# A change to a kernel

A Trainium2 kernel in raw Bass. Each change is traced through the code before it is run; then its result is given, and at the end why.

## The inputs

The reference program's inputs, by name, type and shape:

~~~text
L0_attn_x: float32 [16, 256, 256]
L0_attn_Wq: float32 [2048, 256]
L0_attn_Wk: float32 [512, 256]
L0_attn_Wv: float32 [512, 256]
L0_attn_Wo: float32 [256, 2048]
L0_attn_qn_w: float32 [128]
L0_attn_kn_w: float32 [128]
L0_ffn_gate_w: float32 [256, 768]
L0_ffn_up_w: float32 [256, 768]
L0_ffn_down_w: float32 [768, 256]
L0_ffn_gate_scale: float32 [768]
L0_ffn_up_scale: float32 [768]
L0_ffn_down_scale: float32 [256]
~~~

## The kernel

This version passes the check below. Parts that the changes do not touch are left out, as marked.

~~~python
from contextlib import ExitStack
import numpy as np
import concourse.bass as bass
from concourse import mybir
ALU = mybir.AluOpType
ACT = mybir.ActivationFunctionType
F32 = mybir.dt.float32
F32R = mybir.dt.float32r
BF16 = mybir.dt.bfloat16
I32 = mybir.dt.int32
P = 128
BATCH, T, D = 16, 256, 256
HEADS, KV, DH = 16, 4, 128
GROUP = HEADS // KV
WINDOW = 64
I = 768
KC = D // P
M = I // P
SUB = BATCH * T // P
QKV = (HEADS + 2 * KV) * DH
LN_EPS = 1e-5
RMS_EPS = 1e-6
MASKED = -1e30
X_SLICES = 8
F8_MIN_NORMAL = 2.0 ** -6
F8_MAGIC = 1.5 * 2.0 ** 20
F8_OVER = float(np.float32(2.0 ** 119 * 512 / 464))
class Phase:
    def __init__(self, nc, stack, semaphores, prefix):
        self.nc, self.stack, self.semaphores, self.prefix = nc, stack, semaphores, prefix
    def sb(self, name, shape, dt):
        return self.stack.enter_context(self.nc.sbuf_tensor(self.prefix + name, shape, dt))
    def ps(self, name, shape=(P, 512), dt=F32):
        return self.stack.enter_context(self.nc.psum_tensor(self.prefix + name, list(shape), dt))
    def sem(self, name):
        return self.semaphores.enter_context(self.nc.semaphore(self.prefix + name))
def stand(eng):
    eng.nop(nofuse=True)
# ... lines 39 to 42 left out
    return last
def three(w_hi, w_lo, x_hi, x_lo):
    return [(w_hi, x_hi), (w_hi, x_lo), (w_lo, x_hi)]
def weights_phase(nc, semaphores, dram, keep):
    with ExitStack() as stack:
        ph = Phase(nc, stack, semaphores, "w_")
        raw8 = ph.sb("raw8", [P, M, 3 * D], F32)
        magic = ph.sb("magic", [P, 2, 3 * D], F32)
        q8 = ph.sb("q8", [P, 2, 3 * D], F32)
        over = ph.sb("over", [P, 2, 3 * D], F32)
        raw_scale = ph.sb("raw_scale", [P, 2, M], F32)
        down_s = ph.sb("down_s", [P, D], F32)
        wrow = ph.sb("wrow", [P, 2, DH], F32)
        rope_raw = ph.sb("rope_raw", [P, 2, 2, DH], F32)
        ffn_loaded = [ph.sem(f"ffn_loaded{m}") for m in range(M)]
        rows_loaded = ph.sem("rows_loaded")
        exponent = ph.sem("exponent")
        magic_ready = ph.sem("magic_ready")
        added = ph.sem("added")
        rounded = ph.sem("rounded")
        over_ready = ph.sem("over_ready")
        f8_ready = ph.sem("f8_ready")
        small = ph.sem("small")
        one_plus = ph.sem("one_plus")
        with nc.Block() as block:
            @block.sync
            def _(sp):
                gate = dram["gate_w"].rearrange("(k p) (m i) -> m p k i", p=P, i=P)
                up = dram["up_w"].rearrange("(k p) (m i) -> m p k i", p=P, i=P)
                down = dram["down_w"].rearrange("(m p) d -> m p d", p=P)
                for m in range(M):
                    three_w = raw8[:, m, :].rearrange("p (a k i) -> p a k i", a=3, k=KC)
                    sp.dma_start(three_w[:, 0], gate[m]).then_inc(ffn_loaded[m], 16)
                    sp.dma_start(three_w[:, 1], up[m]).then_inc(ffn_loaded[m], 16)
                    sp.dma_start(raw8[:, m, 2 * D:], down[m]).then_inc(ffn_loaded[m], 16)
                for t in range(2):
                    sp.wait_ge(keep.x_loaded[t], 16)
                sp.wait_ge(rows_loaded, 16 * 9)
            @block.scalar
            def _(act):
                x_in = dram["x"].rearrange("b (t p) d -> p (b t) d", p=P)
                n = SUB // X_SLICES
                for s in range(2):
                    act.dma_start(keep.x[:, s * n:(s + 1) * n, :], x_in[:, s * n:(s + 1) * n, :]).then_inc(keep.x_loaded[s], 16)
                act.dma_start(raw_scale[:, 0, :], dram["gate_s"]).then_inc(rows_loaded, 16)
                act.dma_start(raw_scale[:, 1, :], dram["up_s"]).then_inc(rows_loaded, 16)
                act.dma_start(down_s[:, :], dram["down_s"].partition_broadcast(P)).then_inc(rows_loaded, 16)
                act.dma_start(wrow[:, 0, :], dram["qn"].partition_broadcast(P)).then_inc(rows_loaded, 16)
                act.dma_start(wrow[:, 1, :], dram["kn"].partition_broadcast(P)).then_inc(rows_loaded, 16)
                act.dma_start(rope_raw[:, 0], dram["cos"].rearrange("(t p) d -> p t d", p=P)).then_inc(rows_loaded, 16)
                act.dma_start(rope_raw[:, 1], dram["sin"].rearrange("(t p) d -> p t d", p=P)).then_inc(rows_loaded, 16)
                act.dma_start(keep.ident[:, :], dram["ident"]).then_inc(rows_loaded, 16)
                act.dma_start(keep.mask[:, :], dram["mask"]).then_inc(rows_loaded, 16)
                for s in range(2, X_SLICES):
                    act.dma_start(keep.x[:, s * n:(s + 1) * n, :], x_in[:, s * n:(s + 1) * n, :]).then_inc(keep.x_loaded[s], 16)
            @block.gpsimd
            def _(pool):
                for m in range(M):
                    q, nan = q8[:, m % 2, :], over[:, m % 2, :]
                    pool.wait_ge(rounded, m + 1)
                    if m >= 2:
                        pool.wait_ge(f8_ready, m - 1)
                    pool.tensor_scalar(nan, q, F8_OVER, 0.0, ALU.mult, ALU.mult).then_inc(over_ready, 1)
                    pool.wait_ge(over_ready, m + 1)
                    pool.tensor_tensor(keep.w8[:, m, :], q, nan, ALU.add).then_inc(f8_ready, 1)
            @block.vector
            def _(dve):
                for m in range(M):
                    w, mg, q = raw8[:, m, :], magic[:, m % 2, :], q8[:, m % 2, :]
                    dve.wait_ge(ffn_loaded[m], 16 * 3)
                    if m >= 2:
                        dve.wait_ge(rounded, m - 1)
                    dve.tensor_scalar(mg.bitcast(I32), w.bitcast(I32), 0x7F800000, None, ALU.bitwise_and).then_inc(exponent, 1)
                    dve.wait_ge(exponent, m + 1)
                    dve.tensor_scalar(mg, mg, F8_MIN_NORMAL, F8_MAGIC, ALU.max, ALU.mult).then_inc(magic_ready, 1)
                    dve.wait_ge(magic_ready, m + 1)
                    dve.tensor_tensor(w, w, mg, ALU.add).then_inc(added, 1)
                    dve.wait_ge(added, m + 1)
                    if m >= 2:
                        dve.wait_ge(f8_ready, m - 1)
                    dve.tensor_tensor(q, w, mg, ALU.subtract).then_inc(rounded, 1)
                dve.wait_ge(rows_loaded, 16 * 9)
                dve.tensor_scalar(keep.gate_half[:, :], raw_scale[:, 0, :], 0.5, None, ALU.mult).then_inc(small, 1)
                dve.scalar_tensor_tensor(keep.gate_up[:, :], raw_scale[:, 0, :], 0.5, raw_scale[:, 1, :], ALU.mult, ALU.mult).then_inc(small, 1)
                dve.tensor_scalar(keep.down_half[:, :], down_s[:, :], 0.5, None, ALU.mult).then_inc(small, 1)
                dve.tensor_scalar(wrow[:, :, :], wrow[:, :, :], 1.0, None, ALU.add).then_inc(one_plus, 1)
                dve.wait_ge(one_plus, 1)
                for n in range(2):
                    w = wrow[:, n, :]
                    swapped = w.rearrange("p (s d) -> p s d", s=2)[:, ::-1, :]
                    for t in range(2):
                        dve.tensor_tensor(keep.rope[:, n, 0, t, :], rope_raw[:, 0, t, :], w, ALU.mult).then_inc(small, 1)
                        dve.tensor_tensor(keep.rope[:, n, 1, t, :].rearrange("p (s d) -> p s d", s=2),
                                          rope_raw[:, 1, t, :].rearrange("p (s d) -> p s d", s=2), swapped, ALU.mult).then_inc(small, 1)
def ffn_phase(nc, semaphores, keep, prefix, dram=None, out_dram=None):
    TILE = 512
    SUBS = TILE // P
    TILES = BATCH * T // TILE
    GU_AHEAD = 3
    SPLIT = 4
    CH = 512
    RAW = 4
    PER_TILE = (KC * QKV + HEADS * D) // CH // 4
    with ExitStack() as stack:
        ph = Phase(nc, stack, semaphores, prefix)
        w8 = ph.sb("w8", [P, M, 3 * D], F32R)
        stats = ph.sb("stats", [P, SUBS, 6], F32)
# ... lines 150 to 163 left out
        if dram:
            raw = ph.sb("raw", [P, RAW, CH], F32)
            raw_loaded = [ph.sem(f"raw_loaded{k}") for k in range(RAW)]
            raw_hi = ph.sem("raw_hi")
            raw_split = ph.sem("raw_split")
        def chunks():
            wqkv = dram["wqkv_t"].rearrange("(k p) n -> p k n", p=P)
            wo = dram["wo_t"].rearrange("(h p) n -> p h n", p=P)
            found = []
            for k in range(KC):
                for c in range(QKV // CH):
                    at = slice(c * CH, (c + 1) * CH)
                    found.append((wqkv[:, k, at], keep.wqkv_hi[:, k, at], keep.wqkv_lo[:, k, at]))
            for c in range(HEADS * D // CH):
                at = slice(c * CH, (c + 1) * CH)
                heads = slice(c * CH // D, (c + 1) * CH // D)
                found.append((wo[:, heads, :], keep.wo_hi[:, at], keep.wo_lo[:, at]))
            return found
        gate = [ph.ps(f"gate{k}") for k in range(2)]
        up = [ph.ps(f"up{k}") for k in range(2)]
        turn = [ph.ps(f"turn{k}") for k in range(KC)]
        acc = [ph.ps(f"acc{k}") for k in range(2)]
        w8_ready = ph.sem("w8_ready")
# ... lines 187 to 208 left out
        def wait(eng, sem, value):
            if not isinstance(value, int) or value > 0:
                eng.wait_ge(sem, value)
        def h_place(t, parity, m):
            return (parity * M + m) % SPLIT
        def chunk_at(t, m):
            outside = [0, 1, TILES - 2, TILES - 1]
            if dram and isinstance(t, int) and m < PER_TILE:
                return outside.index(t) * PER_TILE + m
            return None
        def pairs(eng, tile):
            tile(0, 0, 0, 2)
            tile(1, 1, 1, 2)
            with eng.Fori(1, TILES // 2 - 1) as pair:
                tile(2 * pair, 0, 2, 2)
                tile(2 * pair + 1, 1, 2, 2)
            tile(TILES - 2, 0, 2, 1)
            tile(TILES - 1, 1, 2, 0)
        def x_of(t):
            return keep.x[:, bass.ds(t * SUBS, SUBS), :]
        with nc.Block() as block:
            @block.tensor
            def _(pe):
                def turn_y(t):
                    pe.wait_ge(y_ready, SUBS * (t + 1))
                    wait(pe, yt_ready, KC * t)
                    for k in range(KC):
                        for s in range(SUBS):
                            last = pe.transpose(turn[k][:, s * P:(s + 1) * P], y[:, s, k * P:(k + 1) * P], keep.ident[:, :])
                        last.then_inc(turned, 1)
                def gate_up(t, parity, m):
                    step = t * M + m
                    if m == 0:
                        pe.wait_ge(yt_ready, KC * (t + 1))
                    wait(pe, gate_used, step - 1)
                    for a, (bank, ready) in enumerate(((gate[m % 2], gate_ready), (up[m % 2], up_ready))):
                        if a:
                            wait(pe, h_ready, step - 1)
                        parts = []
                        for k in range(KC):
                            w = w8[:, m, a * D + k * P:a * D + (k + 1) * P]
                            parts += [(w, yt_hi[:, parity, k, :]), (w, yt_lo[:, parity, k, :])]
                        product(pe, bank[:, :], parts).then_inc(ready, 1)
                def down(t, parity, m):
                    step = t * M + m
                    pe.wait_ge(h_split, step + 1)
                    place = h_place(t, parity, m)
                    if m == 0:
                        wait(pe, acc_used, 2 * t)
                    w = w8[:, m, 2 * D:]
                    for s in range(SUBS):
                        at = slice(s * P, (s + 1) * P)
                        out = acc[s // 2][:, (s % 2) * D:(s % 2 + 1) * D]
                        last = product(pe, out, [(h_hi[:, place, at], w), (h_lo[:, place, at], w)],
                                       start=(m == 0 and s % 2 == 0), stop=(m == M - 1))
                    last.then_inc(down_done, 1)
                def tile(t, parity, before, after):
                    for m in range(M):
                        if m + GU_AHEAD < M:
                            gate_up(t, parity, m + GU_AHEAD)
                        elif after:
                            gate_up(t + 1, 1 - parity, m + GU_AHEAD - M)
                        down(t, parity, m)
                        if m == 0 and after:
                            turn_y(t + 1)
                turn_y(0)
                pe.wait_ge(w8_ready, 2)
                for m in range(GU_AHEAD):
                    gate_up(0, 0, m)
                pairs(pe, tile)
            @block.scalar
            def _(act):
                def normalise(t, subs):
                    act.wait_ge(nmr_ready, t + 1)
                    wait(act, turned, KC * t)
                    for s in subs:
                        act.activation(y[:, s, :], keep.x[:, bass.ds(t * SUBS + s, 1), :].rearrange("p a d -> p (a d)"), ACT.Identity,
                                       bias=nmr[:, s:s + 1], scale=rstd[:, s:s + 1]).then_inc(y_ready, 1)
                def yt_high(t, parity):
                    for k in range(KC):
                        act.wait_ge(turned, KC * t + k + 1)
                        if k == 0:
                            wait(act, up_ready, M * (t - 1))
                        act.activation(yt_hi[:, parity, k, :], turn[k][:, :], ACT.Copy).then_inc(yt_hi_ready, 1)
                def tanh(t, m):
                    step = t * M + m
                    act.wait_ge(gate_ready, step + 1)
                    wait(act, gate_used, step - 1)
                    act.activation(th[:, m % 2, :], gate[m % 2][:, :], ACT.Tanh, scale=keep.gate_half[:, m:m + 1]).then_inc(th_ready, 1)
                def tile(t, parity, before, after):
                    for m in range(M):
                        step = t * M + m
                        if m + 1 < M:
                            tanh(t, m + 1)
                        elif after:
                            tanh(t + 1, 0)
                        act.wait_ge(h_ready, step + 1)
                        wait(act, down_done, step - SPLIT + 1)
                        act.activation(h_hi[:, h_place(t, parity, m), :], h[:, m % 2, :], ACT.Copy).then_inc(h_hi_ready, 1)
                        n = chunk_at(t, m)
                        if n is not None:
                            act.wait_ge(raw_loaded[n % RAW], 16 * (n // RAW + 1))
                            act.activation(chunks()[n][1], raw[:, n % RAW, :], ACT.Copy).then_inc(raw_hi, 1)
                        if m == 2 and after:
                            yt_high(t + 1, 1 - parity)
                        if m in (4, 5) and after == 2:
                            normalise(t + 2, range(2 * (m - 4), 2 * (m - 3)))
                act.activation(w8[:, 0:M // 2, :], keep.w8[:, 0:M // 2, :], ACT.Copy).then_inc(w8_ready, 1)
                normalise(0, range(SUBS))
                yt_high(0, 0)
                normalise(1, range(SUBS))
                tanh(0, 0)
                pairs(act, tile)
            @block.vector
            def _(dve):
                def statistics(t):
                    wait(dve, nmr_ready, t)
                    if dram and isinstance(t, int) and t < 4:
                        for part in range(t, t + 1 if t < 3 else X_SLICES):
                            dve.wait_ge(keep.x_loaded[part], 16)
                    for s in range(SUBS):
                        dve.bn_stats(stats[:, s, :], keep.x[:, bass.ds(t * SUBS + s, 1), :].rearrange("p a d -> p (a d)")).then_inc(stats_done, 1)
                    for s in range(SUBS):
                        dve.wait_ge(stats_done, SUBS * t + s + 1)
                        stand(dve)
                        dve.bn_aggr(mv[:, s, :], stats[:, s, :]).then_inc(mv_ready, 1)
                def yt_low(t, parity):
                    for k in range(KC):
                        dve.wait_ge(yt_hi_ready, KC * t + k + 1)
                        dve.tensor_tensor(yt_lo[:, parity, k, :], turn[k][:, :], yt_hi[:, parity, k, :].bitcast(F32), ALU.subtract).then_inc(yt_ready, 1)
                def scale_sums(t):
                    dve.wait_ge(down_done, M * (t + 1))
                    wait(dve, x_done, 2 * t)
                    for k in range(2):
                        scale = keep.down_half[:, None, :].broadcast_to([P, 2, D])
                        dve.tensor_tensor(scaled[:, k, :].rearrange("p (s d) -> p s d", d=D), acc[k][:, :].rearrange("p (s d) -> p s d", d=D),
                                          scale, ALU.mult).then_inc(acc_used, 1)
                def tile(t, parity, before, after):
                    for m in range(M):
                        step = t * M + m
                        dve.wait_ge(th_ready, step + 1)
                        dve.scalar_tensor_tensor(gated[:, m % 2, :], th[:, m % 2, :], 1.0, gate[m % 2][:, :], ALU.add, ALU.mult).then_inc(gate_used, 1)
                        dve.wait_ge(up_ready, step + 1)
                        dve.wait_ge(gate_used, step + 1)
                        wait(dve, h_split, step - 1)
                        dve.scalar_tensor_tensor(h[:, m % 2, :], up[m % 2][:, :], keep.gate_up[:, m:m + 1], gated[:, m % 2, :], ALU.mult, ALU.mult).then_inc(h_ready, 1)
                        if m == 1 and before:
                            scale_sums(t - 1)
                        if m == 2 and after:
                            yt_low(t + 1, 1 - parity)
                        if m == 0 and after == 2:
                            statistics(t + 2)
                        n = chunk_at(t, m)
                        if n is not None:
                            hi, lo = chunks()[n][1:]
                            dve.wait_ge(raw_hi, n + 1)
                            dve.tensor_tensor(lo, raw[:, n % RAW, :], hi.bitcast(F32), ALU.subtract).then_inc(raw_split, 1)
                dve.tensor_copy(w8[:, M // 2:, :], keep.w8[:, M // 2:, :]).then_inc(w8_ready, 1)
                statistics(0)
                statistics(1)
                yt_low(0, 0)
                pairs(dve, tile)
                scale_sums(TILES - 1)
            @block.gpsimd
            def _(pool):
                def rstd_of(t):
                    pool.wait_ge(mv_ready, SUBS * (t + 1))
                    wait(pool, y_ready, SUBS * t)
                    stand(pool)
                    pool.tensor_scalar(var[:, :], mv[:, :, 1], 1.0, LN_EPS, ALU.mult, ALU.add).then_inc(var_ready, 1)
                    pool.wait_ge(var_ready, t + 1)
                    pool.tensor_tensor(rstd[:, :], var[:, :], power[:, :], ALU.pow).then_inc(rstd_ready, 1)
                    pool.wait_ge(rstd_ready, t + 1)
                    pool.tensor_tensor(nmr[:, :], mv[:, :, 0], rstd[:, :], ALU.mult).then_inc(mr_ready, 1)
                    pool.wait_ge(mr_ready, t + 1)
                    stand(pool)
                    pool.tensor_scalar(nmr[:, :], nmr[:, :], -1.0, 1.0, ALU.mult, ALU.mult).then_inc(nmr_ready, 1)
                def add_to_x(t, k):
                    pool.wait_ge(acc_used, 2 * t + k + 1)
                    at = keep.x[:, bass.ds(t * SUBS + 2 * k, 2), :].rearrange("p s d -> p (s d)")
                    pool.tensor_tensor(at, at, scaled[:, k, :], ALU.add).then_inc(x_done, 1)
                def tile(t, parity, before, after):
                    for m in range(M):
                        step = t * M + m
                        pool.wait_ge(h_hi_ready, step + 1)
                        place = h_place(t, parity, m)
                        pool.tensor_tensor(h_lo[:, place, :], h[:, m % 2, :], h_hi[:, place, :].bitcast(F32), ALU.subtract).then_inc(h_split, 1)
                        if m in (1, 2) and before:
                            add_to_x(t - 1, m - 1)
                        if m == 3 and after == 2:
                            rstd_of(t + 2)
                pool.memset(power[:, :], -0.5).then_inc(power_set, 1)
                pool.wait_ge(power_set, 1)
                rstd_of(0)
                rstd_of(1)
                pairs(pool, tile)
                add_to_x(TILES - 1, 0)
                add_to_x(TILES - 1, 1)
            @block.sync
            def _(sp):
                if dram:
                    for n, (src, _hi, _lo) in enumerate(chunks()):
                        if n >= RAW:
                            sp.wait_ge(raw_split, n - RAW + 1)
                        place = raw[:, n % RAW, :]
                        if n >= KC * QKV // CH:
                            place = place.rearrange("p (h n) -> p h n", n=D)
                        sp.dma_start(place, src).then_inc(raw_loaded[n % RAW], 16)
                if out_dram is not None:
                    view = out_dram.rearrange("b (t p) d -> p (b t) d", p=P)
                    with sp.Fori(0, TILES) as t:
                        sp.wait_ge(x_done, 2 * t + 2)
                        sp.dma_start(view[:, bass.ds(t * SUBS, SUBS), :], x_of(t)).then_inc(stored, 16)
                    sp.wait_ge(stored, 16 * TILES)
RING = 7
def stages(b, g):
# ... lines 425 to 439 left out
BEFORE = [("Y", KV - 2, 0), ("K", KV - 2, 0), ("K", KV - 2, 1)] + [(what, KV - 1, t) for what in "JTQ" for t in range(2)]
FIRST, STEADY, LAST, AFTER = (fills_of_batch(b) for b in (0, 1, BATCH - 1, BATCH))
assert len(STEADY) % RING == 0 and FIRST[-RING:] == STEADY[-RING:]
class Fills:
    def __init__(self, b):
        self.b = b
        at = b if isinstance(b, int) else 1
# ... lines 447 to 449 left out
        self.start = {-1: 0, 0: len(BEFORE), BATCH: steady + len(LAST)}.get(at, steady)
    def bank(self, what, g, part):
        return (self.start + self.own.index((what, g, part))) % RING
    def contents_before(self, what, g, part):
        n = self.own.index((what, g, part)) - RING
        if n >= 0:
            return self.own[n], self.b
        return (self.former[n], self.b - 1) if self.former else None
def attention_phase(nc, semaphores, keep):
    QB = T // P
    SPAN = [P, P + WINDOW]
    SPANS = sum(SPAN)
    BLOCKS = 3
    HW = GROUP * P
    K_AT, V_AT = HEADS * DH, (HEADS + KV) * DH
    with ExitStack() as stack:
        ph = Phase(nc, stack, semaphores, "a_")
        stats = ph.sb("stats", [P, QB, 6], F32)
        mv = ph.sb("mv", [P, QB, 2], F32)
# ... lines 469 to 553 left out
        def wait(eng, sem, value):
            if not isinstance(value, int) or value > 0:
                eng.wait_ge(sem, value)
        def batches(eng, slot):
            def batch(b):
                for g in range(KV):
                    slot(b, g)
# ... lines 561 to 566 left out
        def x_sub(b, t):
            return keep.x[:, bass.ds(b * QB + t, 1), :].rearrange("p a d -> p (a d)")
        def by_head(ap):
            return ap.rearrange("p (h d) -> p h d", h=GROUP)
        def halves(ap):
            return ap.rearrange("p (h s d) -> p h s d", h=GROUP, s=2)
        with nc.Block() as block:
# ... lines 574 to 592 left out
                def turn_y(f):
                    b = f.b + 1
                    bank = begin(f, "Y", KV - 2, 0)
                    pe.wait_ge(y_ready, QB * (b + 1))
                    for k in range(KC):
                        for t in range(QB):
                            last = pe.transpose(bank[:, k * T + t * P:k * T + (t + 1) * P], y[:, t, k * P:(k + 1) * P], keep.ident[:, :])
                    last.then_inc(y_turned, 1)
# ... lines 601 to 715 left out
                def normalise(b):
                    act.wait_ge(nmr_ready, b + 1)
                    wait(act, y_turned, b)
                    for t in range(QB):
                        act.activation(y[:, t, :], x_sub(b, t), ACT.Identity, bias=nmr[:, t:t + 1], scale=rstd[:, t:t + 1]).then_inc(y_ready, 1)
# ... lines 721 to 828 left out
                def statistics(b):
                    wait(dve, nmr_ready, b)
                    for t in range(QB):
                        dve.bn_stats(stats[:, t, :], x_sub(b, t)).then_inc(stats_done, 1)
                    for t in range(QB):
                        dve.wait_ge(stats_done, QB * b + t + 1)
                        stand(dve)
                        dve.bn_aggr(mv[:, t, :], stats[:, t, :]).then_inc(mv_ready, 1)
# ... lines 837 to 874 left out
                def low(dst, hi, src, done):
                    dve.tensor_tensor(dst, src, hi.bitcast(F32), ALU.subtract).then_inc(done, 1)
                def low_y(f):
                    dve.wait_ge(yt_hi_ready, f.b + 2)
                    low(yt_lo[:, :, :], yt_hi[:, :, :], ring[f.bank("Y", KV - 2, 0)][:, :].rearrange("p (k t) -> p k t", k=KC), yt_ready)
# ... lines 880 to 955 left out
            def _(pool):
                def rstd_of(b):
                    pool.wait_ge(mv_ready, QB * (b + 1))
                    wait(pool, y_ready, QB * b)
                    stand(pool)
                    pool.tensor_scalar(var[:, :], mv[:, :, 1], 1.0, LN_EPS, ALU.mult, ALU.add).then_inc(var_ready, 1)
                    pool.wait_ge(var_ready, b + 1)
                    pool.tensor_tensor(rstd[:, :], var[:, :], power[:, 0, 0:QB], ALU.pow).then_inc(rstd_ready, 1)
                    pool.wait_ge(rstd_ready, b + 1)
                    pool.tensor_tensor(nmr[:, :], mv[:, :, 0], rstd[:, :], ALU.mult).then_inc(mr_ready, 1)
                    pool.wait_ge(mr_ready, b + 1)
                    stand(pool)
                    pool.tensor_scalar(nmr[:, :], nmr[:, :], -1.0, 1.0, ALU.mult, ALU.mult).then_inc(nmr_ready, 1)
                def add_k(b, t):
                    pool.wait_ge(k_sin_done, QB * b + t + 1)
                    pool.tensor_tensor(k_cos[:, t, :], k_cos[:, t, :], k_sin[:, t, :], ALU.add).then_inc(k_added, 1)
                def rs_of_k(b):
                    pool.wait_ge(k_squared, GROUP * QB * (b + 1))
                    stand(pool)
                    pool.tensor_scalar(k_ms[:, :, :], k_ss[:, :, :], 1.0 / DH, RMS_EPS, ALU.mult, ALU.add).then_inc(k_ms_ready, 1)
                    pool.wait_ge(k_ms_ready, b + 1)
                    pool.tensor_tensor(k_rs[:, :, :], k_ms[:, :, :], power[:, :, :], ALU.pow).then_inc(k_rs_ready, 1)
                def scale_k(b, t):
                    pool.wait_ge(k_rs_ready, b + 1)
                    pool.wait_ge(k_added, QB * b + t + 1)
                    pool.tensor_tensor(by_head(k_cos[:, t, :]), by_head(k_cos[:, t, :]), k_rs[:, t, :, None].broadcast_to([P, KV, DH]), ALU.mult).then_inc(k_normed, 1)
                def add_q(n, t):
                    pool.wait_ge(q_sin_done, QB * n + t + 1)
                    pool.tensor_tensor(q_cos[:, t, :], q_cos[:, t, :], q_sin[:, t, :], ALU.add).then_inc(q_added, 1)
                def norm_q(n, parity):
                    pool.wait_ge(q_squared, GROUP * QB * (n + 1))
                    stand(pool)
                    pool.tensor_scalar(q_ms[:, :, :], q_ss[:, :, :], 1.0, DH * RMS_EPS, ALU.mult, ALU.add).then_inc(q_ms_ready, 1)
                    pool.wait_ge(q_ms_ready, n + 1)
                    wait(pool, exp_done, QB * GROUP * (n - 1))
                    pool.tensor_tensor(q_rs[:, parity, :, :], q_ms[:, :, :], power[:, :, :], ALU.pow).then_inc(q_rs_ready, 1)
                def scale_probs(n, heads):
                    for h in heads:
                        pool.wait_ge(inverse_ready, GROUP * n + h + 1)
                        stand(pool)
                        for t in range(QB):
                            to = BLOCKS * P if t else P
                            at = prob[:, h, to - SPAN[t]:to]
                            pool.tensor_scalar(at, at, inverse[:, h, t:t + 1], 1.0, ALU.mult, ALU.mult).then_inc(prob_ready, 1)
                def slot(b, g):
                    f = Fills(b)
# ... lines 1002 to 1036 left out
class Kept:
    def __init__(self, nc, stack):
        def sb(name, shape, dt):
            return stack.enter_context(nc.sbuf_tensor(name, shape, dt))
        self.x = sb("x", [P, SUB, D], F32)
        self.x_loaded = [stack.enter_context(nc.semaphore(f"x_loaded{s}")) for s in range(X_SLICES)]
        self.wqkv_hi = sb("wqkv_hi", [P, KC, QKV], F32R)
        self.wqkv_lo = sb("wqkv_lo", [P, KC, QKV], F32R)
        self.wo_hi = sb("wo_hi", [P, HEADS * D], F32R)
        self.wo_lo = sb("wo_lo", [P, HEADS * D], F32R)
        self.w8 = sb("w8", [P, M, 3 * D], BF16)
        self.gate_half = sb("gate_half", [P, M], F32)
        self.gate_up = sb("gate_up", [P, M], F32)
        self.down_half = sb("down_half", [P, D], F32)
        self.rope = sb("rope", [P, 2, 2, 2, DH], F32)
        self.ident = sb("ident", [P, P], F32)
        self.mask = sb("mask", [P, 2 * P + WINDOW], F32)
def build(nc, dram, out):
    with ExitStack() as stack:
        keep = Kept(nc, stack)
        weights_phase(nc, stack, dram, keep)
        ffn_phase(nc, stack, keep, "f_", dram=dram)
        attention_phase(nc, stack, keep)
        ffn_phase(nc, stack, keep, "g_", out_dram=out)
# ... lines 1061 to 1063 left out
    cos, sin = np.cos(freqs), np.sin(freqs)
# ... lines 1065 to 1072 left out
def kernel(L0_attn_x, L0_attn_Wq, L0_attn_Wk, L0_attn_Wv, L0_attn_Wo, L0_attn_qn_w, L0_attn_kn_w,
# ... lines 1074 to 1086 left out
    arrays, dram = {}, {}
    for name, a in given.items():
        a = np.ascontiguousarray(a)
        arrays[f"in_{name}"] = a
        dram[name] = nc.dram_tensor(f"in_{name}", a.shape, mybir.dt.from_np(a.dtype), kind="ExternalInput").ap()
    out = nc.dram_tensor("out", (BATCH, T, D), F32, kind="ExternalOutput").ap()
# ... lines 1093 to 1095 left out
~~~

## The check

Each version is built for the chip and then run in the instruction-level simulator with its race detector on. The run must end, and the outputs must be finite and agree with the reference within bounds. A version can fail by a data race, a semaphore race, a deadlock, NaN or inf, wrong values, a read of memory that it has not written, or a refusal by the build. The simulator fills memory that was never written with NaN and refuses most reads of bytes that still belong to an earlier tile.

## Change 1, to the kernel above

~~~diff
--- before.py
+++ after.py
@@ -21,7 +21,6 @@
 LN_EPS = 1e-5
 RMS_EPS = 1e-6
 MASKED = -1e30
-X_SLICES = 8
 F8_MIN_NORMAL = 2.0 ** -6
 F8_MAGIC = 1.5 * 2.0 ** 20
 F8_OVER = float(np.float32(2.0 ** 119 * 512 / 464))
@@ -43,97 +42,6 @@
     return last
 def three(w_hi, w_lo, x_hi, x_lo):
     return [(w_hi, x_hi), (w_hi, x_lo), (w_lo, x_hi)]
-def weights_phase(nc, semaphores, dram, keep):
-    with ExitStack() as stack:
-        ph = Phase(nc, stack, semaphores, "w_")
-        raw8 = ph.sb("raw8", [P, M, 3 * D], F32)
-        magic = ph.sb("magic", [P, 2, 3 * D], F32)
-        q8 = ph.sb("q8", [P, 2, 3 * D], F32)
-        over = ph.sb("over", [P, 2, 3 * D], F32)
-        raw_scale = ph.sb("raw_scale", [P, 2, M], F32)
-        down_s = ph.sb("down_s", [P, D], F32)
-        wrow = ph.sb("wrow", [P, 2, DH], F32)
-        rope_raw = ph.sb("rope_raw", [P, 2, 2, DH], F32)
-        ffn_loaded = [ph.sem(f"ffn_loaded{m}") for m in range(M)]
-        rows_loaded = ph.sem("rows_loaded")
-        exponent = ph.sem("exponent")
-        magic_ready = ph.sem("magic_ready")
-        added = ph.sem("added")
-        rounded = ph.sem("rounded")
-        over_ready = ph.sem("over_ready")
-        f8_ready = ph.sem("f8_ready")
-        small = ph.sem("small")
-        one_plus = ph.sem("one_plus")
-        with nc.Block() as block:
-            @block.sync
-            def _(sp):
-                gate = dram["gate_w"].rearrange("(k p) (m i) -> m p k i", p=P, i=P)
-                up = dram["up_w"].rearrange("(k p) (m i) -> m p k i", p=P, i=P)
-                down = dram["down_w"].rearrange("(m p) d -> m p d", p=P)
-                for m in range(M):
-                    three_w = raw8[:, m, :].rearrange("p (a k i) -> p a k i", a=3, k=KC)
-                    sp.dma_start(three_w[:, 0], gate[m]).then_inc(ffn_loaded[m], 16)
-                    sp.dma_start(three_w[:, 1], up[m]).then_inc(ffn_loaded[m], 16)
-                    sp.dma_start(raw8[:, m, 2 * D:], down[m]).then_inc(ffn_loaded[m], 16)
-                for t in range(2):
-                    sp.wait_ge(keep.x_loaded[t], 16)
-                sp.wait_ge(rows_loaded, 16 * 9)
-            @block.scalar
-            def _(act):
-                x_in = dram["x"].rearrange("b (t p) d -> p (b t) d", p=P)
-                n = SUB // X_SLICES
-                for s in range(2):
-                    act.dma_start(keep.x[:, s * n:(s + 1) * n, :], x_in[:, s * n:(s + 1) * n, :]).then_inc(keep.x_loaded[s], 16)
-                act.dma_start(raw_scale[:, 0, :], dram["gate_s"]).then_inc(rows_loaded, 16)
-                act.dma_start(raw_scale[:, 1, :], dram["up_s"]).then_inc(rows_loaded, 16)
-                act.dma_start(down_s[:, :], dram["down_s"].partition_broadcast(P)).then_inc(rows_loaded, 16)
-                act.dma_start(wrow[:, 0, :], dram["qn"].partition_broadcast(P)).then_inc(rows_loaded, 16)
-                act.dma_start(wrow[:, 1, :], dram["kn"].partition_broadcast(P)).then_inc(rows_loaded, 16)
-                act.dma_start(rope_raw[:, 0], dram["cos"].rearrange("(t p) d -> p t d", p=P)).then_inc(rows_loaded, 16)
-                act.dma_start(rope_raw[:, 1], dram["sin"].rearrange("(t p) d -> p t d", p=P)).then_inc(rows_loaded, 16)
-                act.dma_start(keep.ident[:, :], dram["ident"]).then_inc(rows_loaded, 16)
-                act.dma_start(keep.mask[:, :], dram["mask"]).then_inc(rows_loaded, 16)
-                for s in range(2, X_SLICES):
-                    act.dma_start(keep.x[:, s * n:(s + 1) * n, :], x_in[:, s * n:(s + 1) * n, :]).then_inc(keep.x_loaded[s], 16)
-            @block.gpsimd
-            def _(pool):
-                for m in range(M):
-                    q, nan = q8[:, m % 2, :], over[:, m % 2, :]
-                    pool.wait_ge(rounded, m + 1)
-                    if m >= 2:
-                        pool.wait_ge(f8_ready, m - 1)
-                    pool.tensor_scalar(nan, q, F8_OVER, 0.0, ALU.mult, ALU.mult).then_inc(over_ready, 1)
-                    pool.wait_ge(over_ready, m + 1)
-                    pool.tensor_tensor(keep.w8[:, m, :], q, nan, ALU.add).then_inc(f8_ready, 1)
-            @block.vector
-            def _(dve):
-                for m in range(M):
-                    w, mg, q = raw8[:, m, :], magic[:, m % 2, :], q8[:, m % 2, :]
-                    dve.wait_ge(ffn_loaded[m], 16 * 3)
-                    if m >= 2:
-                        dve.wait_ge(rounded, m - 1)
-                    dve.tensor_scalar(mg.bitcast(I32), w.bitcast(I32), 0x7F800000, None, ALU.bitwise_and).then_inc(exponent, 1)
-                    dve.wait_ge(exponent, m + 1)
-                    dve.tensor_scalar(mg, mg, F8_MIN_NORMAL, F8_MAGIC, ALU.max, ALU.mult).then_inc(magic_ready, 1)
-                    dve.wait_ge(magic_ready, m + 1)
-                    dve.tensor_tensor(w, w, mg, ALU.add).then_inc(added, 1)
-                    dve.wait_ge(added, m + 1)
-                    if m >= 2:
-                        dve.wait_ge(f8_ready, m - 1)
-                    dve.tensor_tensor(q, w, mg, ALU.subtract).then_inc(rounded, 1)
-                dve.wait_ge(rows_loaded, 16 * 9)
-                dve.tensor_scalar(keep.gate_half[:, :], raw_scale[:, 0, :], 0.5, None, ALU.mult).then_inc(small, 1)
-                dve.scalar_tensor_tensor(keep.gate_up[:, :], raw_scale[:, 0, :], 0.5, raw_scale[:, 1, :], ALU.mult, ALU.mult).then_inc(small, 1)
-                dve.tensor_scalar(keep.down_half[:, :], down_s[:, :], 0.5, None, ALU.mult).then_inc(small, 1)
-                dve.tensor_scalar(wrow[:, :, :], wrow[:, :, :], 1.0, None, ALU.add).then_inc(one_plus, 1)
-                dve.wait_ge(one_plus, 1)
-                for n in range(2):
-                    w = wrow[:, n, :]
-                    swapped = w.rearrange("p (s d) -> p s d", s=2)[:, ::-1, :]
-                    for t in range(2):
-                        dve.tensor_tensor(keep.rope[:, n, 0, t, :], rope_raw[:, 0, t, :], w, ALU.mult).then_inc(small, 1)
-                        dve.tensor_tensor(keep.rope[:, n, 1, t, :].rearrange("p (s d) -> p s d", s=2),
-                                          rope_raw[:, 1, t, :].rearrange("p (s d) -> p s d", s=2), swapped, ALU.mult).then_inc(small, 1)
 def ffn_phase(nc, semaphores, keep, prefix, dram=None, out_dram=None):
     TILE = 512
     SUBS = TILE // P
@@ -142,7 +50,8 @@
     SPLIT = 4
     CH = 512
     RAW = 4
-    PER_TILE = (KC * QKV + HEADS * D) // CH // 4
+    LOW_AT = {1: [3, 3, 4, 4, 5, 5], TILES - 2: [1, 3, 3, 4, 4, 5, 5], TILES - 1: [1, 2, 2, 3, 3, 4, 4]}
+    assert sum(len(steps) for steps in LOW_AT.values()) == (KC * QKV + HEADS * D) // CH
     with ExitStack() as stack:
         ph = Phase(nc, stack, semaphores, prefix)
         w8 = ph.sb("w8", [P, M, 3 * D], F32R)
@@ -164,6 +73,23 @@
         if dram:
             raw = ph.sb("raw", [P, RAW, CH], F32)
             raw_loaded = [ph.sem(f"raw_loaded{k}") for k in range(RAW)]
+            raw8, magic, q8, over, raw_scale, down_s, wrow, rope_raw = keep.early
+            x_loaded = [ph.sem(f"x_loaded{t}") for t in range(TILES)]
+            ffn_loaded = [ph.sem(f"ffn_loaded{m}") for m in range(M)]
+            scales_loaded = ph.sem("scales_loaded")
+            ident_loaded = ph.sem("ident_loaded")
+            rope_loaded = ph.sem("rope_loaded")
+            mask_loaded = ph.sem("mask_loaded")
+            exponent = ph.sem("exponent")
+            magic_ready = ph.sem("magic_ready")
+            added = ph.sem("added")
+            rounded = ph.sem("rounded")
+            scaled_over = ph.sem("scaled_over")
+            over_ready = ph.sem("over_ready")
+            w8_kept = ph.sem("w8_kept")
+            scales_ready = ph.sem("scales_ready")
+            one_plus = ph.sem("one_plus")
+            rope_ready = ph.sem("rope_ready")
             raw_hi = ph.sem("raw_hi")
             raw_split = ph.sem("raw_split")
         def chunks():
@@ -211,11 +137,11 @@
                 eng.wait_ge(sem, value)
         def h_place(t, parity, m):
             return (parity * M + m) % SPLIT
-        def chunk_at(t, m):
-            outside = [0, 1, TILES - 2, TILES - 1]
-            if dram and isinstance(t, int) and m < PER_TILE:
-                return outside.index(t) * PER_TILE + m
-            return None
+        def chunks_of_step(t, m):
+            if not dram or not isinstance(t, int):
+                return []
+            before = sum(len(steps) for tile, steps in LOW_AT.items() if tile < t)
+            return [before + n for n, at in enumerate(LOW_AT.get(t, [])) if at == m]
         def pairs(eng, tile):
             tile(0, 0, 0, 2)
             tile(1, 1, 1, 2)
@@ -238,6 +164,8 @@
                         last.then_inc(turned, 1)
                 def gate_up(t, parity, m):
                     step = t * M + m
+                    if isinstance(t, int) and t == 0:
+                        pe.wait_ge(w8_ready, m + 1 if dram else 2)
                     if m == 0:
                         pe.wait_ge(yt_ready, KC * (t + 1))
                     wait(pe, gate_used, step - 1)
@@ -271,8 +199,9 @@
                         down(t, parity, m)
                         if m == 0 and after:
                             turn_y(t + 1)
+                if dram:
+                    pe.wait_ge(ident_loaded, 16)
                 turn_y(0)
-                pe.wait_ge(w8_ready, 2)
                 for m in range(GU_AHEAD):
                     gate_up(0, 0, m)
                 pairs(pe, tile)
@@ -305,27 +234,68 @@
                         act.wait_ge(h_ready, step + 1)
                         wait(act, down_done, step - SPLIT + 1)
                         act.activation(h_hi[:, h_place(t, parity, m), :], h[:, m % 2, :], ACT.Copy).then_inc(h_hi_ready, 1)
-                        n = chunk_at(t, m)
-                        if n is not None:
+                        first = dram and isinstance(t, int) and t == 0
+                        if first and m + GU_AHEAD < M:
+                            overflow(m + GU_AHEAD)
+                        if first and m >= M // 2:
+                            for k in (2 * m - M, 2 * m - M + 1):
+                                act.wait_ge(w8_ready, k + 1)
+                                act.activation(keep.w8[:, k, :], w8[:, k, :].bitcast(F32), ACT.Copy).then_inc(w8_kept, 1)
+                        for n in chunks_of_step(t, m + 1):
+                            if n == 0:
+                                act.wait_ge(w8_ready, M)
+                                act.wait_ge(scales_ready, 3)
+                                act.wait_ge(rope_ready, 8)
                             act.wait_ge(raw_loaded[n % RAW], 16 * (n // RAW + 1))
                             act.activation(chunks()[n][1], raw[:, n % RAW, :], ACT.Copy).then_inc(raw_hi, 1)
                         if m == 2 and after:
                             yt_high(t + 1, 1 - parity)
                         if m in (4, 5) and after == 2:
                             normalise(t + 2, range(2 * (m - 4), 2 * (m - 3)))
-                act.activation(w8[:, 0:M // 2, :], keep.w8[:, 0:M // 2, :], ACT.Copy).then_inc(w8_ready, 1)
-                normalise(0, range(SUBS))
-                yt_high(0, 0)
+                def overflow(m):
+                    act.wait_ge(rounded, m + 1)
+                    wait(act, w8_ready, m - 1)
+                    act.activation(over[:, m % 2, :], q8[:, m % 2, :], ACT.Copy, scale=F8_OVER).then_inc(scaled_over, 1)
+                    act.wait_ge(scaled_over, m + 1)
+                    act.activation(over[:, m % 2, :], over[:, m % 2, :], ACT.Copy, scale=0.0).then_inc(over_ready, 1)
+                if dram:
+                    x_in = dram["x"].rearrange("b (t p) d -> p (b t) d", p=P)
+                    def load_x(t):
+                        act.dma_start(x_of(t), x_in[:, t * SUBS:(t + 1) * SUBS, :]).then_inc(x_loaded[t], 16)
+                    load_x(0)
+                    act.dma_start(keep.ident[:, :], dram["ident"]).then_inc(ident_loaded, 16)
+                    act.dma_start(raw_scale[:, 0, :], dram["gate_s"]).then_inc(scales_loaded, 16)
+                    act.dma_start(raw_scale[:, 1, :], dram["up_s"]).then_inc(scales_loaded, 16)
+                    load_x(1)
+                    act.dma_start(down_s[:, :], dram["down_s"].partition_broadcast(P)).then_inc(scales_loaded, 16)
+                    act.dma_start(wrow[:, 0, :], dram["qn"].partition_broadcast(P)).then_inc(rope_loaded, 16)
+                    act.dma_start(wrow[:, 1, :], dram["kn"].partition_broadcast(P)).then_inc(rope_loaded, 16)
+                    act.dma_start(rope_raw[:, 0], dram["cos"].rearrange("(t p) d -> p t d", p=P)).then_inc(rope_loaded, 16)
+                    act.dma_start(rope_raw[:, 1], dram["sin"].rearrange("(t p) d -> p t d", p=P)).then_inc(rope_loaded, 16)
+                    act.dma_start(keep.mask[:, :], dram["mask"]).then_inc(mask_loaded, 16)
+                    for t in range(2, TILES):
+                        load_x(t)
+                    normalise(0, range(SUBS))
+                    overflow(0)
+                    yt_high(0, 0)
+                    overflow(1)
+                    overflow(2)
+                else:
+                    act.activation(w8[:, 0:M // 2, :], keep.w8[:, 0:M // 2, :], ACT.Copy).then_inc(w8_ready, 1)
+                    normalise(0, range(SUBS))
+                    yt_high(0, 0)
+                if dram:
+                    act.wait_ge(scales_ready, 3)
+                tanh(0, 0)
                 normalise(1, range(SUBS))
-                tanh(0, 0)
                 pairs(act, tile)
             @block.vector
             def _(dve):
                 def statistics(t):
                     wait(dve, nmr_ready, t)
                     if dram and isinstance(t, int) and t < 4:
-                        for part in range(t, t + 1 if t < 3 else X_SLICES):
-                            dve.wait_ge(keep.x_loaded[part], 16)
+                        for part in range(t, t + 1 if t < 3 else TILES):
+                            dve.wait_ge(x_loaded[part], 16)
                     for s in range(SUBS):
                         dve.bn_stats(stats[:, s, :], keep.x[:, bass.ds(t * SUBS + s, 1), :].rearrange("p a d -> p (a d)")).then_inc(stats_done, 1)
                     for s in range(SUBS):
@@ -358,15 +328,57 @@
                             yt_low(t + 1, 1 - parity)
                         if m == 0 and after == 2:
                             statistics(t + 2)
-                        n = chunk_at(t, m)
-                        if n is not None:
+                        first = dram and isinstance(t, int) and t == 0
+                        if first and m + GU_AHEAD < M:
+                            round_weights(m + GU_AHEAD)
+                        if dram and isinstance(t, int) and t == 1 and m == 0:
+                            rope_tables()
+                        for n in chunks_of_step(t, m):
                             hi, lo = chunks()[n][1:]
                             dve.wait_ge(raw_hi, n + 1)
                             dve.tensor_tensor(lo, raw[:, n % RAW, :], hi.bitcast(F32), ALU.subtract).then_inc(raw_split, 1)
-                dve.tensor_copy(w8[:, M // 2:, :], keep.w8[:, M // 2:, :]).then_inc(w8_ready, 1)
-                statistics(0)
-                statistics(1)
-                yt_low(0, 0)
+                def round_weights(m):
+                    w, mg, q = raw8[:, m, :], magic[:, m % 2, :], q8[:, m % 2, :]
+                    dve.wait_ge(ffn_loaded[m], 16 * 3)
+                    wait(dve, rounded, m - 1)
+                    dve.tensor_scalar(mg.bitcast(I32), w.bitcast(I32), 0x7F800000, None, ALU.bitwise_and).then_inc(exponent, 1)
+                    dve.wait_ge(exponent, m + 1)
+                    dve.tensor_scalar(mg, mg, F8_MIN_NORMAL, F8_MAGIC, ALU.max, ALU.mult).then_inc(magic_ready, 1)
+                    dve.wait_ge(magic_ready, m + 1)
+                    dve.tensor_tensor(w, w, mg, ALU.add).then_inc(added, 1)
+                    dve.wait_ge(added, m + 1)
+                    wait(dve, w8_ready, m - 1)
+                    dve.tensor_tensor(q, w, mg, ALU.subtract).then_inc(rounded, 1)
+                def scale_tables():
+                    dve.wait_ge(scales_loaded, 16 * 3)
+                    dve.tensor_scalar(keep.gate_half[:, :], raw_scale[:, 0, :], 0.5, None, ALU.mult).then_inc(scales_ready, 1)
+                    dve.scalar_tensor_tensor(keep.gate_up[:, :], raw_scale[:, 0, :], 0.5, raw_scale[:, 1, :], ALU.mult, ALU.mult).then_inc(scales_ready, 1)
+                    dve.tensor_scalar(keep.down_half[:, :], down_s[:, :], 0.5, None, ALU.mult).then_inc(scales_ready, 1)
+                def rope_tables():
+                    dve.wait_ge(rope_loaded, 16 * 4)
+                    dve.tensor_scalar(wrow[:, :, :], wrow[:, :, :], 1.0, None, ALU.add).then_inc(one_plus, 1)
+                    dve.wait_ge(one_plus, 1)
+                    for n in range(2):
+                        w = wrow[:, n, :]
+                        swapped = w.rearrange("p (s d) -> p s d", s=2)[:, ::-1, :]
+                        for t in range(2):
+                            dve.tensor_tensor(keep.rope[:, n, 0, t, :], rope_raw[:, 0, t, :], w, ALU.mult).then_inc(rope_ready, 1)
+                            dve.tensor_tensor(keep.rope[:, n, 1, t, :].rearrange("p (s d) -> p s d", s=2),
+                                              rope_raw[:, 1, t, :].rearrange("p (s d) -> p s d", s=2), swapped, ALU.mult).then_inc(rope_ready, 1)
+                if dram:
+                    statistics(0)
+                    round_weights(0)
+                    scale_tables()
+                    round_weights(1)
+                    yt_low(0, 0)
+                    round_weights(2)
+                    statistics(1)
+                    dve.wait_ge(scales_ready, 3)
+                else:
+                    dve.tensor_copy(w8[:, M // 2:, :], keep.w8[:, M // 2:, :]).then_inc(w8_ready, 1)
+                    statistics(0)
+                    statistics(1)
+                    yt_low(0, 0)
                 pairs(dve, tile)
                 scale_sums(TILES - 1)
             @block.gpsimd
@@ -383,6 +395,9 @@
                     pool.wait_ge(mr_ready, t + 1)
                     stand(pool)
                     pool.tensor_scalar(nmr[:, :], nmr[:, :], -1.0, 1.0, ALU.mult, ALU.mult).then_inc(nmr_ready, 1)
+                def finish_weights(m):
+                    pool.wait_ge(over_ready, m + 1)
+                    pool.tensor_tensor(w8[:, m, :], q8[:, m % 2, :], over[:, m % 2, :], ALU.add).then_inc(w8_ready, 1)
                 def add_to_x(t, k):
                     pool.wait_ge(acc_used, 2 * t + k + 1)
                     at = keep.x[:, bass.ds(t * SUBS + 2 * k, 2), :].rearrange("p s d -> p (s d)")
@@ -393,6 +408,8 @@
                         pool.wait_ge(h_hi_ready, step + 1)
                         place = h_place(t, parity, m)
                         pool.tensor_tensor(h_lo[:, place, :], h[:, m % 2, :], h_hi[:, place, :].bitcast(F32), ALU.subtract).then_inc(h_split, 1)
+                        if dram and isinstance(t, int) and t == 0 and m + GU_AHEAD < M:
+                            finish_weights(m + GU_AHEAD)
                         if m in (1, 2) and before:
                             add_to_x(t - 1, m - 1)
                         if m == 3 and after == 2:
@@ -400,6 +417,9 @@
                 pool.memset(power[:, :], -0.5).then_inc(power_set, 1)
                 pool.wait_ge(power_set, 1)
                 rstd_of(0)
+                if dram:
+                    for m in range(GU_AHEAD):
+                        finish_weights(m)
                 rstd_of(1)
                 pairs(pool, tile)
                 add_to_x(TILES - 1, 0)
@@ -407,6 +427,14 @@
             @block.sync
             def _(sp):
                 if dram:
+                    gate_w = dram["gate_w"].rearrange("(k p) (m i) -> m p k i", p=P, i=P)
+                    up_w = dram["up_w"].rearrange("(k p) (m i) -> m p k i", p=P, i=P)
+                    down_w = dram["down_w"].rearrange("(m p) d -> m p d", p=P)
+                    for m in range(M):
+                        three_w = raw8[:, m, :].rearrange("p (a k i) -> p a k i", a=3, k=KC)
+                        sp.dma_start(three_w[:, 0], gate_w[m]).then_inc(ffn_loaded[m], 16)
+                        sp.dma_start(three_w[:, 1], up_w[m]).then_inc(ffn_loaded[m], 16)
+                        sp.dma_start(raw8[:, m, 2 * D:], down_w[m]).then_inc(ffn_loaded[m], 16)
                     for n, (src, _hi, _lo) in enumerate(chunks()):
                         if n >= RAW:
                             sp.wait_ge(raw_split, n - RAW + 1)
@@ -414,6 +442,7 @@
                         if n >= KC * QKV // CH:
                             place = place.rearrange("p (h n) -> p h n", n=D)
                         sp.dma_start(place, src).then_inc(raw_loaded[n % RAW], 16)
+                    sp.wait_ge(mask_loaded, 16)
                 if out_dram is not None:
                     view = out_dram.rearrange("b (t p) d -> p (b t) d", p=P)
                     with sp.Fori(0, TILES) as t:
@@ -1039,7 +1068,10 @@
         def sb(name, shape, dt):
             return stack.enter_context(nc.sbuf_tensor(name, shape, dt))
         self.x = sb("x", [P, SUB, D], F32)
-        self.x_loaded = [stack.enter_context(nc.semaphore(f"x_loaded{s}")) for s in range(X_SLICES)]
+        with ExitStack() as early:
+            self.early = [early.enter_context(nc.sbuf_tensor(name, shape, F32)) for name, shape in (
+                ("raw8", [P, M, 3 * D]), ("magic", [P, 2, 3 * D]), ("q8", [P, 2, 3 * D]), ("over", [P, 2, 3 * D]),
+                ("raw_scale", [P, 2, M]), ("down_s", [P, D]), ("wrow", [P, 2, DH]), ("rope_raw", [P, 2, 2, DH]))]
         self.wqkv_hi = sb("wqkv_hi", [P, KC, QKV], F32R)
         self.wqkv_lo = sb("wqkv_lo", [P, KC, QKV], F32R)
         self.wo_hi = sb("wo_hi", [P, HEADS * D], F32R)
@@ -1054,7 +1086,6 @@
 def build(nc, dram, out):
     with ExitStack() as stack:
         keep = Kept(nc, stack)
-        weights_phase(nc, stack, dram, keep)
         ffn_phase(nc, stack, keep, "f_", dram=dram)
         attention_phase(nc, stack, keep)
         ffn_phase(nc, stack, keep, "g_", out_dram=out)
~~~

### Trace

1. The hunks in order.
 - `X_SLICES` is removed.
 - `weights_phase` is removed with its block, semaphores and waits.
 - `PER_TILE` becomes `LOW_AT` with an assert on the chunk count.
 - `ffn_phase` with `dram` takes eight early buffers from `keep.early` and gets new semaphores (`x_loaded[t]`, `ffn_loaded[m]`, `rounded`, `over_ready` and others).
 - `chunk_at` becomes `chunks_of_step`.
 - PE: `gate_up` waits per weight block on `w8_ready`, and a wait on `ident_loaded` is added.
 - ACT: `overflow`, the copy of `w8` into `keep.w8`, chunk highs one step earlier, the x and small loads, and a new prologue.
 - DVE: `round_weights`, `scale_tables`, `rope_tables`, and a new prologue.
 - Pool: `finish_weights`.
 - SP: the weight loads and a wait on `mask_loaded`.
 - `Kept` allocates the early buffers inside an inner stack that closes before `wqkv_hi`.
 - `build` drops the call of `weights_phase`.

2. Constants. TILES = 4096/512 = 8 and M = 6. Chunks number (2·3072 + 4096)/512 = 20, and `LOW_AT` holds 6 + 7 + 7 = 20, so the assert holds. No entry is 0, so every chunk meets `chunks_of_step(t, m + 1)` on ACT for some m from 0 to 4. Tile 1 takes n = 0..5, tile 6 takes 6..12, tile 7 takes 13..19.

3. Aliasing. Early bytes per partition are 18432 + 3·6144 + 48 + 1024 + 1024 + 2048 = 41008. `wqkv_hi` and `wqkv_lo` take 24576 each, 49152 in all, so if the freed space is given out again the early buffers lie under these two. Could chunk 0 overwrite bytes still in use? Its first write is on ACT in tile 1, m = 2, after `act.wait_ge(w8_ready, M)`, `act.wait_ge(scales_ready, 3)` and `act.wait_ge(rope_ready, 8)`. `w8_ready` at 6 implies `over_ready` 6 and `rounded` 6, so `raw8`, `magic`, `q8` and `over` are finished. The other two cover `raw_scale`, `down_s`, `wrow` and `rope_raw`. DVE lows follow through `raw_hi`. These waits close the overlap.

4. Ring `raw` of 4. Chunk n needs `raw_split` n − 3. In tile 6, ACT at m = 4 writes 11 and 12, which need the lows of 7 and 8; DVE does those at m = 3, before the `h_ready` of m = 4 that ACT has already awaited. In tile 7, m = 3, chunks 18 and 19 need 14 and 15, done at m = 2. The chunk stream does not stall.

5. Two-slot buffers. `round_weights(m)` writes `magic` slot m % 2 after `rounded` m − 1, and `q8` after `w8_ready` m − 1. `overflow(m)` writes `over` after `w8_ready` m − 1, and its in-place second activation follows `scaled_over` m + 1. `finish_weights(m)` waits for `over_ready` m + 1, which implies `rounded` m + 1. For m = 2, slot 0 is free once `w8_ready` is 1. No unordered pair appears. The overflow test still works arithmetically: 448·2^119·512/464 is below 2^128, so the product with 0.0 is a zero. The operands are SBUF fp32 on ACT, with immediate scale, which the ScalarE affine `scale * in + bias` covers.

6. Start-up. DVE runs `statistics(0)`, `round_weights(0)` (`rounded` 1), `scale_tables` and `round_weights(1)` (2), then `yt_low(0, 0)`. ACT runs `normalise(0)`, `overflow(0)`, `yt_high(0, 0)` (`yt_hi_ready` 2), `overflow(1)`, `overflow(2)`. Pool runs `rstd_of(0)`, the finishes 0..2, `rstd_of(1)`. `yt_low(0, 0)` needs `yt_hi_ready` 1 and 2; ACT reaches them after `overflow(0)`, which needs only `rounded` 1. `round_weights(2)` needs `w8_ready` 1, which Pool gives from `over_ready` 1. PE passes `ident_loaded`, `turn_y(0)`, and `gate_up` for m = 0, 1 and 2 as `w8_ready` reaches 3; the last also needs `gate_used` 1 and `h_ready` 1 from DVE step 0. `tanh(0, 0)` precedes `normalise(1)`, whose `nmr_ready` 2 follows `statistics(1)`. The prologue drains.

7. Tile 0, m = 0, called with after = 2. DVE gives `h_ready` 1, runs `statistics(2)`, then `round_weights(3)` (`rounded` 4). ACT gives `h_hi_ready` 1, then `overflow(3)` waits for `rounded` 4 and gets it. Pool gives `h_split` 1 and `w8_ready` 4. PE `gate_up(0, 0, 3)` passes once step 1 gives `gate_used` 2 and `h_ready` 2.

8. Tile 0, m = 1. DVE ends with `round_weights(4)`, so `rounded` is 5. ACT runs `overflow(4)`, and Pool brings `w8_ready` to 5. No cycle here. `yt_hi_ready` is still 2, since only `yt_high(0, 0)` has run.

9. Tile 0, m = 2. Both engines now have a second transfer in this step. Which order does each use? DVE, after `h_ready` 3, meets first
 `if m == 2 and after: yt_low(t + 1, 1 - parity)`
 and only later
 `if first and m + GU_AHEAD < M: round_weights(m + GU_AHEAD)`, with 2 + 3 = 5 < 6.
 `yt_low(1, 1)` begins with `dve.wait_ge(yt_hi_ready, KC * t + k + 1)`, which is 2·1 + 0 + 1 = 3.

10. ACT in the same step, after the `h_hi` copy, meets first
 `if first and m + GU_AHEAD < M: overflow(m + GU_AHEAD)`
 and only later
 `if m == 2 and after: yt_high(t + 1, 1 - parity)`.
 `overflow(5)` begins with `act.wait_ge(rounded, m + 1)`, which is `rounded` ≥ 6.

11. Can either value arrive from elsewhere? `rounded` is incremented only at the end of `round_weights`; five calls have run (0, 1, 2, 3, 4), and the sixth stands behind `yt_low(1, 1)` on DVE. `yt_hi_ready` is incremented only in `yt_high`; two increments have happened, and the third stands behind `overflow(5)` on ACT. Each engine passes its waits in program order, so DVE waits at 2 for 3 while ACT waits at 5 for 6. Neither `first` nor `after` depends on data: t is the Python int 0 and after is 2. The cycle closes on every schedule.

12. Remaining places. Pool at m = 2 would stop in `finish_weights(5)` at `over_ready` 6, and PE would stop where it needs `w8_ready` 6 or later work; both are consequences. The saved weights (k = 2m − 6 and 2m − 5 for m = 3..5) cover 0..5, each after `w8_ready` k + 1. SP holds the block open until `mask_loaded`, and DVE waits for all of `x_loaded[3..7]` in `statistics(3)`. The bodies of `product` and the buffer lines 150 to 163 are left out and do not bear on the two waits.

13. Weighing. The aliasing of the early buffers is the boldest new access, and the three waits before chunk 0 guard it. The crossed order of `overflow(5)`/`yt_high(1)` against `yt_low(1)`/`round_weights(5)` is certain and lies in the first tile, before any chunk or alias is touched. A small chance remains that the build objects earlier to handles used after the inner stack closes. The forecast is a hang in tile 0, step 2, of the first FFN phase.

Verdict before the run: it deadlocks (chance of passing: 2 in 100).

### Result

The version deadlocked.

~~~text
DeadlockException: Deadlock detected!
simulate(): machine quiescent with 9 timeline(s) still parked — deadlock:
  Core 0: ACT waits for DVE, DVE waits for ACT.
  The program has branches, so an instruction said to be still to come may never run.
  Core 0: ACT is stuck at I-947 (EventSemaphore, just before kernel.py:258): f_rounded (Sem125) is 5 and must be >= 6. DVE I-1536 (TensorTensor, kernel.py:351) would add 1, but comes 7 instructions after I-1524, where DVE is stuck.
  Core 0: DVE is stuck at I-1524 (TensorTensor, kernel.py:308): f_yt_hi_ready (Sem144) is 2 and must be >= 3. ACT I-952 (Activation, kernel.py:221) would add 1, but comes 3 instructions after I-947, where ACT is stuck; 9 more instructions would add to it.
  Core 0: PE is stuck at I-143 (EventSemaphore, just before kernel.py:40): f_w8_ready (Sem134) is 5 and must be >= 6. PL I-2056 (TensorTensor, kernel.py:400) would add 1, but PL is stuck at it.
  Core 0: PL is stuck at I-2056 (TensorTensor, kernel.py:400): f_over_ready (Sem127) is 5 and must be >= 6. ACT I-950 (Activation, kernel.py:260) would add 1, but comes 2 instructions after I-947, where ACT is stuck.
  Core 0: SP is stuck at I-2313 (DMACopy, kernel.py:444): f_raw_split (Sem133) is 0 and must be >= 1. DVE I-1620 (TensorTensor, kernel.py:339) would add 1, but comes 57 instructions after I-1524, where DVE is s
~~~

## Trying a fix

Steps 9 to 11 already found this. ACT at I-947 is `overflow(5)`, wanting `f_rounded` 6 against 5; DVE at I-1524 is `yt_low(1, 1)`, wanting `f_yt_hi_ready` 3 against 2. ACT must run `yt_high` before `overflow` there, matching DVE's order. The PE and PL lines follow from it.

~~~diff
--- before.py
+++ after.py
@@ -236,6 +236,4 @@
                         act.activation(h_hi[:, h_place(t, parity, m), :], h[:, m % 2, :], ACT.Copy).then_inc(h_hi_ready, 1)
                         first = dram and isinstance(t, int) and t == 0
-                        if first and m + GU_AHEAD < M:
-                            overflow(m + GU_AHEAD)
                         if first and m >= M // 2:
                             for k in (2 * m - M, 2 * m - M + 1):
@@ -251,4 +249,6 @@
                         if m == 2 and after:
                             yt_high(t + 1, 1 - parity)
+                        if first and m + GU_AHEAD < M:
+                            overflow(m + GU_AHEAD)
                         if m in (4, 5) and after == 2:
                             normalise(t + 2, range(2 * (m - 4), 2 * (m - 3)))
~~~

At m = 2, `yt_high(1, 1)` needs `turned` 3 and 4, which PE gives in `turn_y(1)` at m = 0. DVE then passes `yt_low` and reaches `round_weights(5)`, whose `w8_ready` 4 is already there, so `rounded` becomes 6 and `overflow(5)` follows. Steps m = 0 and 1 keep their order, and no count or size changes. The remaining risk is a fault after tile 0, above all in the early buffers under `wqkv_hi` and `wqkv_lo`, which this run had not reached. Chance of passing: 88 in 100.

The patched version passed the check.

The check passes, so the hang is gone and no other fault shows; the patched version was not run on a chip. The patch cures the fault and keeps the whole change. It gives up only that at m = 2 `overflow(5)` queues behind the two copies of `yt_high(1, 1)`. "ACT must run" is too strong: moving `round_weights` ahead of `yt_low` on DVE would also break the cycle, though no run tested it.

## Why change 1 failed

An engine's later instruction cannot feed a wait that its own queue is parked behind; the rule comes from the code and the message. Before the change `rounded` lived in the separate block of `weights_phase`, so the tile loops held no wait on rounding. A chip would hang too: the waits are real, and the Trainium skill's page on debugging hangs names unsatisfiable semaphore waits as a cause.

The trace in hindsight. Steps 9 to 11 decided it, and the message bears them out. Step 12's stops of Pool and PE are confirmed too. One statement is false. Step 13 says the fault lies "before any chunk or alias is touched"; SP is parked on `raw_split` 1, the wait in front of chunk 4, so the loads of chunks 0 to 3 into `raw` were already issued. The split of the chunks had not begun. The pass of the patched version settles, for the simulator, the doubts on the early buffers under `wqkv_hi` and on handles used after the inner stack closes. Step 3's placement was an assumption, which it stated.

To carry over. When work is interleaved into per-engine loops, list for each step the order of the added call and its neighbours on every engine that takes part, and check that the waits close no cycle, in which each engine is parked ahead of the increment that another in the cycle waits for. A wait ahead of an increment in one direction alone is harmless if it closes no longer cycle through other engines. Look first at the steps where several such calls fall together, here m = 2 of tile 0.
